# A change to a kernel

A Trainium2 kernel in raw Bass. Each change is traced through the code before it is run; then its result is given, and at the end why.

## The inputs

From the reference program:

~~~python
kernel_name = 'mk_gps_d1_gnn_r8_8e0326'
~~~

The reference program's inputs, by name, type and shape:

~~~text
x: float32 [384, 1024]
src: int32 [6528]
dst: int32 [6528]
edge_type_5: int32 [6528]
L0_gnn_edge_type_weights: float32 [4]
L0_gnn_wq: float32 [1024, 1024]
L0_gnn_bq: float32 [1024]
L0_gnn_wk: float32 [1024, 1024]
L0_gnn_bk: float32 [1024]
L0_gnn_wv: float32 [1024, 1024]
L0_gnn_bv: float32 [1024]
L0_gnn_wiq: float32 [1024, 1024]
L0_gnn_biq: float32 [1024]
L0_gnn_wik: float32 [1024, 1024]
L0_gnn_bik: float32 [1024]
L0_gnn_wiv: float32 [1024, 1024]
L0_gnn_biv: float32 [1024]
L0_gnn_wo: float32 [1024, 1024]
L0_gnn_bo: float32 [1024]
L0_mix_Wqkv: float32 [1024, 3072]
L0_mix_W1: float32 [64, 64]
L0_mix_b1: float32 [64]
L0_mix_W2: float32 [64, 1]
L0_mix_b2: float32 [1]
L0_mix_Wout: float32 [1024, 1024]
L0_mix_bout: float32 [1024]
L0_ffn_q_node_w: float32 [15, 1024]
L0_ffn_q_node_b: float32 [15]
L0_ffn_q_w1: float32 [16, 1024, 64]
L0_ffn_q_b1: float32 [16, 64]
L0_ffn_q_w2: float32 [16, 64, 1024]
L0_ffn_q_b2: float32 [16, 1024]
L0_ffn_k_node_w: float32 [15, 1024]
L0_ffn_k_node_b: float32 [15]
L0_ffn_k_w1: float32 [16, 1024, 64]
L0_ffn_k_b1: float32 [16, 64]
L0_ffn_k_w2: float32 [16, 64, 1024]
L0_ffn_k_b2: float32 [16, 1024]
L0_ffn_v_node_w: float32 [15, 1024]
L0_ffn_v_node_b: float32 [15]
L0_ffn_v_w1: float32 [16, 1024, 64]
L0_ffn_v_b1: float32 [16, 64]
L0_ffn_v_w2: float32 [16, 64, 1024]
L0_ffn_v_b2: float32 [16, 1024]
~~~

## The kernel

This version passes the check below. Parts that the changes do not touch are left out, as marked.

~~~python
from contextlib import ExitStack
import concourse.bass as bass
from concourse import mybir
F32 = mybir.dt.float32
F32R = mybir.dt.float32r
BF16 = mybir.dt.bfloat16
I32 = mybir.dt.int32
ALU = mybir.AluOpType
ACT = mybir.ActivationFunctionType
AX_X = mybir.AxisListType.X
P = 128
N = 384
D = 1024
NT = N // P
KT = D // P
MB = 256
GROUPS = D // MB
# ... lines 18 to 21 left out
LEAVES = 16
# ... lines 23 to 31 left out
U_FFN = U_OUT + 2 * GROUPS
UNITS = U_FFN + 6 * GROUPS
U_SORT = U_FFN + GROUPS
U_DEEP = U_FFN + 2
U_STAGE = [U_SORT + GROUPS * s for s in range(5)]
U_FIRST, U_SECOND = [U_STAGE[0], U_STAGE[3]], [U_STAGE[1], U_STAGE[2], U_STAGE[4]]
BRANCH = (1, 0, 2)
# ... lines 39 to 44 left out
def w_slot(n):
    return n % 4 if n >= U_SORT else n % 2
def raw_slot(n):
# ... lines 48 to 53 stand in the diff
WO_END = (1, 4, 7, 8)
PRE = LN_FILLS
class Index:
    def __init__(self, base, it=None, step=0):
        self.base, self.it, self.step = base, it, step
    def __add__(self, k):
        return Index(self.base + k, self.it, self.step)
    def value(self, times=1, plus=0):
        fixed = self.base * times + plus
        return fixed if self.it is None else self.it * (self.step * times) + fixed
    def slot(self, k):
        assert self.step % k == 0
        return self.base % k
    def turn(self, k):
        assert self.step % k == 0
        return Index(self.base // k, self.it, self.step // k)
class Steps:
    def __init__(self, eng, sem):
        self.eng, self.sem, self.n, self.it, self.per = eng, sem, 0, None, 0
    def begin(self, it, per):
        self.base, self.it, self.per = self.n, it, per
    def end(self, turns):
        assert self.n - self.base == self.per, (self.n - self.base, self.per)
        self.n, self.it = self.base + self.per * turns, None
    def done(self, ins):
        self.n += 1
        ins.then_inc(self.sem, 1)
        self.eng.wait_ge(self.sem, self.n if self.it is None else self.it * self.per + self.n)
def fill_of(n):
    late = n.base >= U_FFN
# ... lines 84 to 89 stand in the diff
T_MIX0 = 0
def t_mix(g, k):
# ... lines 92 to 118 left out
KEY_SPLIT = KEY_TILES // 2
PR = 6
TTR_START = 3.0e38
def program(nc, x, wstream, ecols, erows, pp_in, table, w1m, w2m, bo, bout, nodes, leaf_b, krow, xn, x1d, hs, yq, yv, out):
    with ExitStack() as ctx:
        def sb(name, shape, dt):
            return ctx.enter_context(nc.sbuf_tensor(name, shape, dt))
        def region(name, kib, *layouts):
            made = []
            for layout in layouts:
                with ExitStack() as s:
                    made.append([s.enter_context(nc.sbuf_tensor(n, sh, dt)) for n, sh, dt in layout])
            sb(name, [P, int(kib * 256)], F32)
            return made
        def sem(name):
            return ctx.enter_context(nc.semaphore(name))
# ... lines 135 to 137 left out
        act3 = [P, KT, N]
        T_X, T_Q, T_K, T_V = 0, KT, 2 * KT, 3 * KT
        slots01, pad, tile8 = 2 * KT * MB, 1024, KT * N
# ... lines 141 to 148 stand in the diff
                [("hi_to_pad", [P, slots01], F32), ("w1_raw", [P, 3 * DH], F32), ("w1_hi", [P, 3 * DH], F32R),
                 ("w1_lo", [P, 3 * DH], F32R), ("row_e", [HG, N], F32)],
                [("hi_to_pad2", [P, slots01], F32), ("mask01", [P, 2, N], F32)],
                [("hi_to_v", [P, to_v], F32), ("mask0", [P, NT, N], F32), ("diag", [P, 2, P], F32),
                 ("erow_i", [P, 2, ET], I32), ("erow", [P, 2, ET], F32)],
                [("hi_to_k3", [P, to_k], F32), ("key_a", [P, 4 * KEY_SPLIT * P], F32)],
                [("hi_to_x2", [P, to_x], F32), ("oTm_hi", act3, F32R), ("oTg_hi", act3, F32R), ("y_acc", [P, NT, D], F32),
                 ("node_raw", [P, KT, 48], F32), ("node_both", [P, KT, 96], F32R),
                 ("neg_leaf", [P, D], BF16), ("nsel", [P, N], BF16), ("h_tmp", [P, N], F32),
                 ("dec", [P, NT, 3, LEAVES], F32), ("lev1", [P, NT * 3, 2], F32), ("lev2", [P, NT * 3, 4], F32),
# ... lines 159 to 176 stand in the diff
                [("lo_to_x", [P, to_x], F32), ("act_lo", [P, 4 * KT, N], F32R)],
# ... lines 178 to 181 left out
                [("lo_to_v_half", [P, to_v + tile8 // 2], F32), ("ecol_i", [P, 3, ET], I32), ("ecol", [P, 3, ET], F32),
                 ("ekey", [P, ET], F32), ("edup", [P, ET], F32), ("etmp", [P, ET], F32), ("tri", [P, P], F32), ("junk", [P, 4, P], BF16)],
# ... lines 184 to 190 stand in the diff
        xg = [xg01[:, 0, :], xg01[:, 1, :], xg2[:, :]]
        raws = [raw[:, 0, :], raw[:, 1, :], raw2[:, :], raw3[:, :]]
        w4_hi_half, w4_lo_half = (a[:, :, :].rearrange("p a b -> p (a b)").rearrange("p (q m) -> p q m", m=512)
# ... lines 194 to 205 stand in the diff
        selT = [selT_k, selT_q, selT_v]
        v_hi, v_lo = v_st[:, :, :, 0, :], v_st[:, :, :, 1, :]
# ... lines 208 to 211 left out
        (x_sb,), (p_ring, pT_hi, pT_lo), (xT_hi, xT_lo, h_nat), (y_ring2,) = region(
            "region_x", 18, [("x_sb", [P, NT, D], F32)],
# ... lines 214 to 223 stand in the diff
        rowneg, rowsum, rowinv, halfb2 = (small[:, c:c + 1] for c in range(42, 46))
# ... lines 225 to 229 left out
        def bank(name):
            return ctx.enter_context(nc.psum_tensor(name, [P, 512], F32))
        with ExitStack() as alias:
            y_bank = alias.enter_context(nc.psum_tensor("y_bank", [P, 2 * NT, 512], F32))
        s_bank = [bank(f"s_bank{i}") for i in range(3)]
        t_bank = [bank(f"t_bank{i}") for i in range(2)]
# ... lines 236 to 241 stand in the diff
        resid_in = sem("resid_in")
        w1_in, node_in = sem("w1_in"), sem("node_in")
        table_set, table_in, edge_out = sem("table_set"), sem("table_in"), sem("edge_out")
        raw_in = [sem(f"raw_in{s}") for s in range(4)]
        consts_ready = sem("consts_ready")
        w_hi_ready, w_lo_ready, w_lo_pool = sem("w_hi_ready"), sem("w_lo_ready"), sem("w_lo_pool")
# ... lines 248 to 274 left out
        b_in, b_hi, b_lo = ([sem(f"{n}{k}") for k in range(5)] for n in ("b_in", "b_hi", "b_lo"))
        b1_masked = {k: sem(f"b1_masked{k}") for k in (0, 3)}
        route_set, sort_set, counts_ready, counted = sem("route_set"), sem("sort_set"), sem("counts_ready"), sem("counted")
        selx_ready, oh_ready, meta_ready = sem("selx_ready"), sem("oh_ready"), sem("meta_ready")
        inv_full, idx_ready, rows_ready = sem("inv_full"), sem("idx_ready"), sem("rows_ready")
        rows_filled, xn_out, x1_out, x1_in = sem("rows_filled"), sem("xn_out"), sem("x1_out"), sem("x1_in")
        xg_in = [sem(f"xg_in{t}") for t in range(NT)]
        x_full, x_a, x_v = sem("x_full"), sem("x_a"), sem("x_v")
        xT_hi_ready, xT_ready, sw_ready = sem("xT_hi_ready"), sem("xT_ready"), sem("sw_ready")
        st_full, st_done = sem("st_full"), sem("st_done")
        hn_out, hw_in = sem("hn_out"), sem("hw_in")
        hn_full, hn_ready = sem("hn_full"), sem("hn_ready")
        h_full, h_ready = sem("h_full"), sem("h_ready")
        hT_full, hT_hi_ready, hT_ready = sem("hT_full"), sem("hT_hi_ready"), sem("hT_ready")
        y_full, y_act, y_dve = sem("y_full"), sem("y_act"), sem("y_dve")
# ... lines 290 to 295 left out
        dve_step, act_step, pool_step = sem("dve_step"), sem("act_step"), sem("pool_step")
# ... lines 297 to 308 stand in the diff
        def _(sp):
            for t in range(NT):
                sp.dma_start(x_sb[:, t, :], x[t * P:(t + 1) * P, :]).then_inc(x_in[t], 16)
            for s in range(2):
                sp.dma_start(raw[:, s, :], wstream[s]).then_inc(raw_in[s], 16)
# ... lines 314 to 341 left out
        def _(pool):
# ... lines 343 to 445 left out
            def bias_rows(k):
                raw_b, _, base = bias_at[k]
# ... lines 448 to 458 left out
            nc.gpsimd.affine_select(out=neg_leaf[:, :], in_=neg_leaf[:, :], compare_op=ALU.is_ge, fill=0.0,
                                    base=DH - 1, pattern=[[-1, D]], channel_multiplier=DH).then_inc(leaf_ready, 1)
# ... lines 461 to 466 stand in the diff
                                    pattern=[[1, P]], channel_multiplier=-1).then_inc(route_set, 1)
            def mask_b1(k):
                raw_b, _, base = bias_at[k]
                at = raw_b[base:base + LEAVES, :]
# ... lines 471 to 473 left out
                nc.gpsimd.affine_select(out=at, in_=at, compare_op=ALU.is_ge, fill=-BIG,
                                        base=DH - 1, pattern=[[-1, D]], channel_multiplier=DH).then_inc(b1_masked[k], 1)
                pool.wait_ge(b1_masked[k], 1)
            def store_x(t):
                rows = slice(t * P, (t + 1) * P)
                pool.wait_ge(ln_v, 2 * (NT + t) + 1)
                pool.dma_start(x1d[rows, :], x1[:, t, :]).then_inc(x1_out, 16)
                pool.wait_ge(ln_a, NT + t + 1)
                pool.dma_start(xn[rows, :], nat[:, t, :]).then_inc(xn_out, 16)
            def at_rows(ints, t):
                return bass.IndirectOffsetOnAxis(ap=ints[:, t:t + 1], axis=0)
            def gather_x(ints):
# ... lines 486 to 491 stand in the diff
            store_x(1)
            pool.wait_ge(wo_full, WO_END[-1])
            nc.gpsimd.iota(iota[:, :], [[1, N]], 0, 0, True).then_inc(sort_set, 1)
            nc.gpsimd.iota(meta[:, :, 0], [[0, NT]], 0, 1, True).then_inc(sort_set, 1)
            nc.gpsimd.iota(meta[:, :, 1], [[P, NT]], 0, 0, True).then_inc(sort_set, 1)
            nc.gpsimd.memset(selx[:, :, :], 0.0).then_inc(sort_set, 1)
            store_x(2)
            pool.wait_ge(xn_out, 16 * NT)
# ... lines 500 to 514 stand in the diff
                pool.wait_ge(y_act, NT + t + 1)
                pool.wait_ge(y_dve, NT + t + 1)
                pool.dma_start(yq[t * P:(t + 1) * P, :], y_rows[1][t]).then_inc(yq_out, 16)
            pool.wait_ge(yq_out, 16 * NT)
            for t in range(NT):
# ... lines 520 to 525 stand in the diff
                    pool.dma_start(yv[half][t * P:(t + 1) * P, :], y_rows[2][t][:, half * 512:(half + 1) * 512]) \
# ... lines 527 to 535 left out
        def _(act):
# ... lines 537 to 540 left out
            def split_hi(n):
                s, to = raw_slot(n.base), w_slot(n.base)
                act.wait_ge(raw_in[s], 16 * raw_turn(n.base))
                if n.it is None and U_OUT + 6 <= n.base <= U_FFN:
                    act.wait_ge(wo_full, WO_END[n.base - U_OUT - 6])
                elif n.it is None and n.base >= U_SORT:
                    stage, u = divmod(n.base - U_SORT, GROUPS)
                    if stage == 0:
                        act.wait_ge(g_full, fill_of(n + -1).value() if u < 2 else OUT_FILL0)
                    elif stage in (1, 4):
                        act.wait_ge(h_full, PAIRS * (stage // 4) + u + NT)
                    else:
# ... lines 553 to 558 stand in the diff
                    f = fill_of(n) + m
# ... lines 560 to 813 left out
            def leaf_hi(k):
                raw_b, to, base = bias_at[k]
                at = slice(base, base + LEAVES)
                if k in b1_masked:
                    act.wait_ge(b1_masked[k], 1)
                else:
                    act.wait_ge(b_in[k], 32 if k == 5 else 16)
                if k == 4:
                    act.wait_ge(y_full, 2 * (PAIRS + NT))
                nc.scalar.activation(to[at, :], raw_b[at, :], ACT.Copy).then_inc(b_hi[k], 1)
# ... lines 824 to 826 left out
            def take_x(c):
                if c == 0:
                    act.wait_ge(x1_out, 16 * NT)
                if c == 2 * NT:
                    act.wait_ge(xT_ready, PAIRS)
                t = c % (2 * NT) // 2
                act.wait_ge(x_full, c + 1)
                src = t_bank[0] if c < 2 * NT else g_bank[1]
                nc.scalar.activation(xrows[:, 0:4, t * P:(t + 1) * P], src[:, :].rearrange("p (k n) -> p k n", n=P),
                                     ACT.Copy).then_inc(x_a, 1)
            def window(i):
# ... lines 838 to 850 stand in the diff
                nc.scalar.activation(hq_win[:, 2 * c:2 * c + n, :],
                                     s_bank[c][:, 0:n * MB].rearrange("p (t m) -> p t m", m=MB),
                                     ACT.Copy).then_inc(hn_ready, 1)
            def take_h(i):
# ... lines 855 to 861 stand in the diff
                    act.wait_ge(y_full, 2 * (i - PAIRS + 1))
                nc.scalar.activation(hT_hi[:, i % PAIRS, :, :], o_bank[:, 0:MB].rearrange("p (c n) -> p c n", n=P),
                                     ACT.Copy).then_inc(hT_hi_ready, 1)
            def take_y(b, t):
# ... lines 866 to 868 left out
                nc.scalar.activation(y_rows[b][t][:, 512:1024], y_bank[:, 2 * t + 1, :], ACT.Copy).then_inc(y_act, 1)
            def take_back(d):
                t, j = divmod(d % (2 * NT), 2)
                if d == 2 * NT:
                    act.wait_ge(w_lo_ready, lo_turn(U_SECOND[2] + 1) + 1)
                act.wait_ge(bt_full, d + 1)
                to, src = (kf_hi, t_bank[d % 2]) if d < 2 * NT else (qf_hi, g_bank[1])
                nc.scalar.activation(to[:, 4 * j:4 * j + 4, t * P:(t + 1) * P],
                                     src[:, :].rearrange("p (k n) -> p k n", n=P), ACT.Copy).then_inc(bt_hi, 1)
            act.wait_ge(bias_zeroed, 2)
# ... lines 879 to 888 stand in the diff
            split_hi(Index(U_SORT))
            take_x(2)
            window(0)
# ... lines 892 to 897 stand in the diff
            split_hi(Index(U_SORT + 2))
# ... lines 899 to 914 stand in the diff
                for b in ((0, 1), (2,))[f]:
                    u0 = U_SECOND[b]
                    for p in range(PAIRS):
# ... lines 918 to 925 left out
                        if b < 2 and p >= NT:
                            split_hi(Index(u0 + GROUPS + p - NT))
                        if (b, p) == (0, 2):
# ... lines 929 to 938 stand in the diff
                            take_y(b, p - NT)
# ... lines 940 to 967 left out
        def _(dve):
# ... lines 969 to 1334 left out
            for a in range(1, 4):
                w = 2 ** a
                pair = level[a][:, :, :].rearrange("p q (i c) -> p q i c", c=2)
# ... lines 1338 to 1354 left out
            def leaf_lo(k):
                raw_b, to, base = bias_at[k]
                at, low_at = slice(base, base + LEAVES), slice(base + 32, base + 32 + LEAVES)
                dve.wait_ge(b_hi[k], 1)
# ... lines 1359 to 1365 stand in the diff
            V.memset(lower[:, :, 0:1], 0.0)
# ... lines 1367 to 1392 left out
            def groups():
                V.tensor_scalar(pidx[:, :], steps[:, 0:PAIRS], 1.0 / P, None, ALU.mult)
                for f in range(3):
                    last = V.tensor_tensor(groupf[:, f * PAIRS:(f + 1) * PAIRS, 0:GROUPS - 1],
                                           starts[:, f:f + 1, 1:GROUPS].to_broadcast([P, PAIRS, GROUPS - 1]),
                                           steps[:, 1:PAIRS + 1, None].to_broadcast([P, PAIRS, GROUPS - 1]), ALU.is_lt)
# ... lines 1399 to 1412 stand in the diff
                own.done(V.tensor_tensor(vhigh[:, :], vhigh[:, :], vmid[:, :], ALU.add))
                V.tensor_copy(meta[:, :, 2], vhigh[:, :])
                V.tensor_tensor(meta[:, :, 3], rank_of[:, 2, :], vhigh[:, :], ALU.subtract).then_inc(meta_ready, 1)
            def inverse_of(n, at, ints):
                dve.wait_ge(inv_full, min(n, 1) + 1)
                own.done(V.reduce_sum(idxf[:, n, :], s_bank[2][:, at:at + 2 * NT].rearrange("p (s c) -> p s c", c=2), AX_X))
                V.tensor_copy(ints, idxf[:, n, :]).then_inc(idx_ready, 1)
# ... lines 1420 to 1430 left out
            def take_x(c):
                if c == 1:
                    dve.wait_ge(x1_out, 16 * NT)
                if c == 2 * NT + 1:
                    dve.wait_ge(xT_hi_ready, PAIRS)
                t = c % (2 * NT) // 2
                dve.wait_ge(x_full, c + 1)
                src = t_bank[1] if c < 2 * NT else g_bank[1]
                V.tensor_copy(xrows[:, 4:8, t * P:(t + 1) * P], src[:, :].rearrange("p (k n) -> p k n", n=P)).then_inc(x_v, 1)
            def window(i):
# ... lines 1441 to 1447 stand in the diff
                p = i % PAIRS
                V.tensor_tensor(hT_lo[:, p, :, :], o_bank[:, 0:MB].rearrange("p (c n) -> p c n", n=P), hT_hi[:, p, :, :],
                                ALU.subtract).then_inc(hT_ready, 1)
            def take_y(b, t):
# ... lines 1452 to 1454 left out
                V.tensor_copy(y_rows[b][t][:, 0:512], y_bank[:, 2 * t, :]).then_inc(y_dve, 1)
            def take_back(d):
# ... lines 1457 to 1459 left out
                at, cols = slice(4 * j, 4 * j + 4), slice(t * P, (t + 1) * P)
# ... lines 1461 to 1475 left out
            inverse_of(1, 80, idx_v)
            inverse_of(2, 72, at_v)
# ... lines 1478 to 1487 stand in the diff
            take_x(3)
            first_linear(3, (0,))
            window(0)
# ... lines 1491 to 1511 stand in the diff
                    u0 = U_SECOND[b]
                    for p in range(PAIRS):
# ... lines 1514 to 1523 left out
                        if (b, p) == (0, 2):
# ... lines 1525 to 1534 stand in the diff
                            take_y(b, p - NT)
# ... lines 1536 to 1546 left out
            def take_last(t):
                dve.wait_ge(t_hi, hi_turn(T_FFN0 + t) + 1)
                at = slice(t * P, (t + 1) * P)
# ... lines 1550 to 1574 left out
        def _(pe):
            mm = nc.tensor.matmul
            def product(out, pairs):
                todo = [(a[i], b[j]) for a, b in pairs for i, j in ((0, 0), (0, 1), (1, 0))]
# ... lines 1579 to 2002 left out
            def x_T(c):
                t, j = divmod(c % (2 * NT), 2)
                if j == 0:
                    pe.wait_ge(xg_in[t], 16 * (c // (2 * NT) + 1))
                if c == 0:
                    taken(fill_of(Index(U_FFN + 1)))
                if 2 <= c < 2 * NT:
                    pe.wait_ge((x_a, x_v)[j], c // 2)
                if c == 2 * NT:
                    pe.wait_ge(h_ready, PAIRS)
                if c > 2 * NT:
                    pe.wait_ge((x_v, x_a)[j], (c + j) // 2)
                turn(xg[t], t, j, t_bank[j] if c < 2 * NT else g_bank[1]).then_inc(x_full, 1)
# ... lines 2016 to 2048 left out
            for u in range(1, GROUPS):
# ... lines 2050 to 2055 left out
                def in_first(m, k):
# ... lines 2057 to 2066 left out
                    if (u, m, k) == (2, 1, 2):
# ... lines 2068 to 2071 left out
                        inverse_perm(1, 72, slice(2, 4)).then_inc(inv_full, 1)
# ... lines 2073 to 2078 left out
                        sel_T(2)
                    if (u, m) == (3, 1) and k in (1, 2):
# ... lines 2081 to 2096 stand in the diff
                    pe.wait_ge(hw_in, 16)
                    src = hq_win[:, p, :]
                else:
                    pe.wait_ge(h_ready, PAIRS * (f // 2) + p + 1)
# ... lines 2101 to 2108 left out
            def q_hidden_rows():
                for c in range(2):
# ... lines 2111 to 2113 left out
                    for t in ((0, 1), (2,))[c]:
                        for m in range(2):
                            at = (t - 2 * c) * MB + m * P
                            last = nc.tensor.transpose(s_bank[c][:, at:at + P], hc[:, m, t * P:(t + 1) * P], ident[:, :])
                    last.then_inc(hn_full, 1)
            def first_pair(i, between):
                f, p = divmod(i, PAIRS)
                if p < GROUPS:
                    pe.wait_ge(w_hi_ready, U_FIRST[f] + p + 1)
                if i < 2:
                    taken(Index(OUT_FILL0 - 1 + i))
# ... lines 2125 to 2147 stand in the diff
                        pe.wait_ge(s, NT * (b - 1) + t + 1)
# ... lines 2149 to 2159 stand in the diff
                if t == 0:
                    pe.wait_ge(b_lo[(1, 2, 4)[b]], 1)
# ... lines 2162 to 2164 left out
            def second_pair(b, p, between):
# ... lines 2166 to 2169 left out
                pe.wait_ge(hT_ready, PAIRS * b + p + 1)
                for half in range(2):
# ... lines 2172 to 2178 stand in the diff
                            last = mm(out, x[:, p, c, :], w, start=False, stop=True, skip_group_check=True)
                    last.then_inc(y_full, 1)
                    between(half)
            for f in range(2):
                i0 = PAIRS * f
# ... lines 2184 to 2192 left out
                for b in ((0, 1), (2,))[f]:
                    for p in range(PAIRS):
                        def in_pair(half):
                            if (p, half) == (0, 0):
# ... lines 2197 to 2204 stand in the diff
            def last_scores(t, between=None):
# ... lines 2206 to 2208 left out
                pe.wait_ge((y_dve, y_act, y_dve)[t], 2 * NT + (1, 1, 2)[t])
# ... lines 2210 to 2336 left out
~~~

## The check

Each version is built for the chip and then run in the instruction-level simulator with its race detector on. The run must end, and the outputs must be finite and agree with the reference within bounds. A version can fail by a data race, a semaphore race, a deadlock, NaN or inf, wrong values, a read of memory that it has not written, or a refusal by the build. The simulator fills memory that was never written with NaN and refuses most reads of bytes that still belong to an earlier tile.

## Change 1, to the kernel above

~~~diff
--- before.py
+++ after.py
@@ -48,6 +48,7 @@
     return n % 2 if n < U_DEEP else (n - U_DEEP) % 4
 def raw_turn(n):
     return sum(raw_slot(u) == raw_slot(n) for u in range(n)) + 1
+HI_ON_POOL = [U_SECOND[b] + u for b in (0, 2) for u in range(2)]
 def lo_turn(n):
     return sum((u in ON_POOL) == (n in ON_POOL) for u in range(n))
 LN_FILLS = 2 * NT
@@ -84,6 +85,7 @@
     return Index(2 * n.base + PRE + (LN_FILLS - 2 * GROUPS if late else 0), n.it, 2 * n.step)
 OUT_FILL0 = fill_of(Index(U_SORT)).value()
 PAIRS = NT + GROUPS - 1
+MOVING = PAIRS - 2
 ROWS = PAIRS * P
 LAST = ((0, 0), (1, 0), (0, 1), (1, 1), (2, 0), (2, 1))
 FILL_AT = U_K0 + 8
@@ -141,8 +143,8 @@
         to_x, to_q, to_k, to_v = (slots01 + pad + i * tile8 for i in range(4))
         (w4_hi,), (_, act_hi), (_, w1_raw, w1_hi, w1_lo, row_e), (_, mask01), (_, mask0, diag, erow_i, erow), (_, key_a), \
             (_, oTm_hi, oTg_hi, y_acc, node_raw, node_both, neg_leaf, nsel, h_tmp, dec, lev1, lev2, lev3, sel,
-             counts, before, rowf, starts, groupf, pidx, groupc, tilef, gapped, gapf, vhigh, vmid, ones_b, tri_b), \
-            (_, hq_win, iota, idxf, meta, selT_q), (_, raw2, xg2), (vf_hi, _, pTf_hi, _, kf_hi, qf_hi, hT_hi, hT_lo), (_, pf_ring) = region(
+             counts, before, rowf, starts, groupf, pidx, chosen, places, digits, sums, gapped, gapf, vhigh, vmid, ones_b, tri_b), \
+            (_, hq_win, iota, idxf, meta, selT_q, selW2), (_, raw2, xg2), (vf_hi, _, pTf_hi, _, kf_hi, qf_hi, hT_hi, hT_lo), (_, pf_ring) = region(
                 "region_hi", 68,
                 [("w4_hi", [P, 4 * KT, MB], F32R)],
                 [("hi_to_x", [P, to_x], F32), ("act_hi", [P, 4 * KT, N], F32R)],
@@ -159,18 +161,19 @@
                  ("lev3", [P, NT * 3, 8], F32), ("sel", [P, NT * 3, LEAVES], F32),
                  ("counts", [P, NT * 3, 2, GROUPS], BF16), ("before", [P, NT * 3, GROUPS], F32),
                  ("rowf", [P, NT * 3], F32), ("starts", [P, 3, GROUPS], F32), ("groupf", [P, 3 * PAIRS, GROUPS], F32),
-                 ("pidx", [P, PAIRS], F32), ("groupc", [P, 3 * PAIRS], F32), ("tilef", [P, 3 * PAIRS], F32),
+                 ("pidx", [P, PAIRS], F32), ("chosen", [P, 2, 3, PAIRS], F32), ("places", [P, 3, MOVING], F32),
+                 ("digits", [P, 2, 3, MOVING], F32), ("sums", [P, 2], F32),
                  ("gapped", [P, NT, GROUPS], F32), ("gapf", [P, NT], F32), ("vhigh", [P, NT], F32), ("vmid", [P, NT], F32),
                  ("ones_b", [P, P], BF16), ("tri_b", [P, P], BF16)],
                 [("hi_to_q", [P, to_q], F32), ("hq_win", [P, PAIRS, MB], F32), ("iota", [P, N], F32),
-                 ("idxf", [P, 3, NT], F32), ("meta", [P, NT, 4], BF16), ("selT_q", [P, NT, P], F32R)],
+                 ("idxf", [P, 3, NT], F32), ("meta", [P, NT, 4], BF16), ("selT_q", [P, NT, P], F32R), ("selW2", [P, P], F32R)],
                 [("hi_to_k2", [P, to_k], F32), ("raw2", [P, KT * MB], F32), ("xg2", [P, D], F32)],
                 [("vf_hi", [P, NT, D], F32R), ("rest_of_slots01", [P, slots01 + pad - NT * D], F32), ("pTf_hi", [P, NT, N], F32R),
                  ("rest_of_x_hi", [P, (KT - NT) * N], F32), ("kf_hi", act3, F32R), ("qf_hi", act3, F32R),
                  ("hT_hi", [P, PAIRS, 2, P], F32R), ("hT_lo", [P, PAIRS, 2, P], F32R)],
                 [("hi_past_pTf", [P, to_x + NT * N], F32), ("pf_ring", [P, NT, N], F32)])
         (w4_lo,), (_, act_lo), (_, hid, w2bd, eidx, ew), (_, mask2, rinv), \
-            (_, key_b), (_, ecol_i, ecol, ekey, edup, etmp, tri, junk), (_, oTm_lo, oTg_lo, bo_b, bout_b), (_, hc, oh, selx), (_, raw3, b_raw1), \
+            (_, key_b), (_, ecol_i, ecol, ekey, edup, etmp, tri, junk), (_, oTm_lo, oTg_lo, bo_b, bout_b), (_, hc, oh, selx), (_, win2_hi, win2_lo), (_, raw3, b_raw1), (_, win2v_lo), \
             (vf_lo, _, pTf_lo, _, kf_lo, qf_lo, xg01, selT_k, selT_v, selW) = region(
                 "region_lo", 68,
                 [("w4_lo", [P, 4 * KT, MB], F32R)],
@@ -184,7 +187,9 @@
                 [("lo_to_x2", [P, to_x], F32), ("oTm_lo", act3, F32R), ("oTg_lo", act3, F32R), ("bo_b", [P, D], F32),
                  ("bout_b", [P, D], F32)],
                 [("lo_to_q", [P, to_q], F32), ("hc", [P, 2, N], F32), ("oh", [P, 3, NT, N], BF16), ("selx", [P, NT * 3, P], BF16)],
+                [("lo_to_w2", [P, to_q + 2 * N], F32), ("win2_hi", [P, KT, P], F32R), ("win2_lo", [P, KT, P], F32R)],
                 [("lo_to_k2", [P, to_k], F32), ("raw3", [P, KT * MB], F32), ("b_raw1", [P, D], F32)],
+                [("lo_to_k4", [P, to_k + KT * MB], F32), ("win2v_lo", [P, KT, P], F32R)],
                 [("vf_lo", [P, NT, D], F32R), ("rest_of_slots01_lo", [P, slots01 + pad - NT * D], F32), ("pTf_lo", [P, NT, N], F32R),
                  ("rest_of_x_lo", [P, (KT - NT) * N], F32), ("kf_lo", act3, F32R), ("qf_lo", act3, F32R),
                  ("xg01", [P, 2, D], F32), ("selT_k", [P, NT, P], F32R), ("selT_v", [P, NT, P], F32R), ("selW", [P, 2, P], F32R)])
@@ -194,12 +199,12 @@
                                   for a in (w4_hi, w4_lo))
         w_hi, w_lo = ([a[:, s * KT:(s + 1) * KT, :] for s in range(4)] for a in (w4_hi, w4_lo))
         mask8 = [mask01[:, 0, :], mask01[:, 1, :], mask2[:, :]]
-        (q_st, q_lo, k_st, v_st), (x1, b2_st, b1_st, b_raw0), (xrows,) = region(
+        (q_st, q_lo, k_st, v_st), (x1, b2_st, b1_st, b_raw0), (xrows, _, win2v_hi) = region(
                 "region_heads", 24,
                 [("q_st", [P, 2, 2, N], F32R), ("q_lo", [P, 2, 2, N], F32R), ("k_st", [P, 2, 2, N], F32R),
                  ("v_st", [P, NT, HG, 2, DH], F32R)],
                 [("x1", [P, NT, D], F32), ("b2_st", [P, D], F32R), ("b1_st", [P, D], F32R), ("b_raw0", [P, D], F32)],
-                [("xrows", act3, F32)])
+                [("xrows", act3, F32), ("heads_to_raw", [P, 2 * D], F32), ("win2v_hi", [P, KT, P], F32R)])
         b1_by_group = b1_st[:, :].rearrange("p (g m) -> p g m", m=MB)
         node_hi, node_lo = node_both[:, :, 0:48], node_both[:, :, 48:96]
         bias_at = [(b_raw0, b1_st, 0), (b_raw1, b2_st, 0), (b_raw0, b2_st, 64), (b_raw1, b1_st, 64), (b_raw0, b2_st, 64)]
@@ -214,10 +219,13 @@
             [("p_ring", [P, PR, N], F32), ("pT_hi", [P, NT, N], F32R), ("pT_lo", [P, NT, N], F32R)],
             [("xT_hi", [P, 2, KT, P], F32R), ("xT_lo", [P, 2, KT, P], F32R), ("h_nat", [P, 2, MB], F32)],
             [("y_ring2", [P, NT, D], F32)])
+        win_hi, win_lo = ([[a[:, 0, :, :], a[:, 1, :, :], b[:, :, :]] for b in two]
+                          for a, two in ((xT_hi, (win2_hi, win2v_hi)), (xT_lo, (win2_lo, win2v_lo))))
+        win_sel = [[selW[:, 0, :], selW[:, 1, :], b] for b in (selW2[:, :], selT_k[:, 0, :])]
         y_rows = [[y_ring[:, t, :] for t in range(NT)], xg, [y_ring2[:, t, :] for t in range(NT)]]
-        route = sb("route", [P, 5 * NT + 6 * PAIRS], I32)
+        route = sb("route", [P, 5 * NT + 2], I32)
         idx_k, idx_v, at_v, gap_q, rank_q = (route[:, NT * i:NT * i + NT] for i in range(5))
-        group_of, tile_of = (route[:, 5 * NT + 3 * PAIRS * i:5 * NT + 3 * PAIRS * (i + 1)] for i in range(2))
+        packed = route[:, 5 * NT:5 * NT + 2]
         small = sb("small", [P, 160], F32)
         nbias, esum, rsum = small[:, 0:PR], small[:, PR:2 * PR], small[:, 2 * PR:3 * PR]
         alpha, nalpha = small[:, 18:30], small[:, 30:42]
@@ -236,6 +244,7 @@
         g_bank = [bank(f"g_bank{i}") for i in range(2)]
         o_bank = bank("o_bank")
         tri_bank = s_bank[2][:, 0:P]
+        h_bank = [[g_bank[f], g_bank[1 - f], s_bank[2]] for f in range(2)]
         wo_bank = [s_bank, [t_bank[0], t_bank[1], o_bank]]
         ln_bank = [[g_bank, s_bank[1:3], t_bank], [g_bank, s_bank[1:3], g_bank]]
         x_in, small_in = [sem(f"x_in{t}") for t in range(NT)], sem("small_in")
@@ -297,12 +306,16 @@
         block = ctx.enter_context(nc.Block())
         def flat(a):
             return a.rearrange("p a b -> p (a b)")
-        def tile_at(tile, f, p):
+        def load_packed(engine, which):
+            return nc.values_load(packed[0:1, which:which + 1], engines=(engine,), min_val=0, max_val=4 ** (3 * MOVING) - 1,
+                                  skip_runtime_bounds_check_because="twelve digits of two bits")
+        def digit(value, f, p, most):
+            return nc.s_assert_within((value >> (2 * (MOVING * f + p - 1))) & 3, 0, most,
+                                      skip_runtime_bounds_check_because="the sort clamps each digit")
+        def tile_at(tiles, f, p):
             if p in (0, PAIRS - 1):
-                at = slice(0, P) if p == 0 else slice((NT - 1) * P, N)
-            else:
-                at = bass.ds(tile[PAIRS * (f + 1) + p] * P, P)
-            return at, at
+                return slice(0, P) if p == 0 else slice((NT - 1) * P, N)
+            return bass.ds(digit(tiles, f + 1, p, NT - 1) * P, P)
         def next_bias(col, s, it):
             return Index(col + 2, it, 4) if s == 0 else Index(col + 4, it, C_ZERO - (col + 4))
         @block.sync
@@ -461,6 +474,9 @@
             nc.gpsimd.memset(nsel[:, :], 0.0).then_inc(leaf_ready, 1)
             for i in range(PAIRS + 1):
                 nc.gpsimd.memset(steps[:, i:i + 1], float(i * P)).then_inc(route_set, 1)
+            for f in range(3):
+                for i in range(MOVING):
+                    nc.gpsimd.memset(places[:, f, i:i + 1], float(4 ** (MOVING * f + i))).then_inc(route_set, 1)
             nc.gpsimd.memset(ones_b[:, :], 1.0).then_inc(route_set, 1)
             own.done(nc.gpsimd.memset(tri_b[:, :], 1.0))
             nc.gpsimd.affine_select(out=tri_b[:, :], in_=tri_b[:, :], compare_op=ALU.is_gt, fill=0.0, base=0,
@@ -486,6 +502,12 @@
                 for t in range(NT):
                     nc.gpsimd.indirect_dma_start(xg[t], None, xn, at_rows(ints, t), bounds_check=N - 1,
                                                  oob_is_err=False).then_inc(xg_in[t], 16)
+            def split_hi(n):
+                stage, u = divmod(n - U_SORT, GROUPS)
+                pool.wait_ge(raw_in[raw_slot(n)], 16 * raw_turn(n))
+                pool.wait_ge(h_full, PAIRS * (stage // 4) + u + NT)
+                pool.wait_ge(w_hi_ready, n)
+                nc.gpsimd.tensor_copy(flat(w_hi[w_slot(n)][:, :, :]), raws[raw_slot(n)]).then_inc(w_hi_ready, 1)
             mask_b1(0)
             mask_b1(3)
             store_x(0)
@@ -500,15 +522,17 @@
             pool.wait_ge(idx_ready, 1)
             gather_x(idx_k)
             pool.wait_ge(idx_ready, 4)
-            pool.wait_ge(x_full, 2 * NT)
-            gather_x(idx_v)
             pool.wait_ge(rows_filled, 16)
             pool.wait_ge(hn_ready, 2)
             for t in range(NT):
                 nc.gpsimd.indirect_dma_start(hs, at_rows(gap_q, t), hq_win[:, t, :], None, bounds_check=ROWS - 1,
                                              oob_is_err=False).then_inc(hn_out, 16)
+            split_hi(HI_ON_POOL[0])
             pool.wait_ge(hn_out, 16 * NT)
             pool.dma_start(hq_win[:, :, :], hs.rearrange("(s p) m -> p s m", p=P)).then_inc(hw_in, 16)
+            split_hi(HI_ON_POOL[1])
+            pool.wait_ge(x_full, 2 * NT)
+            gather_x(idx_v)
             pool.wait_ge(b_lo[2], 1)
             bias_rows(4)
             for t in range(NT):
@@ -520,6 +544,8 @@
                 pool.wait_ge(bt_full, 2 * t + 2)
                 nc.gpsimd.indirect_dma_start(y_ring[:, t, :], None, yq, at_rows(rank_q, t), bounds_check=N - 1,
                                              oob_is_err=False).then_inc(back_in[t], 16)
+                if t:
+                    split_hi(HI_ON_POOL[1 + t])
             for t in range(NT):
                 for half in range(2):
                     pool.wait_ge((y_dve, y_act)[half], 2 * NT + t + 1)
@@ -553,6 +579,8 @@
                         act.wait_ge(y_full, 2 * (PAIRS * (stage - 2) + u + NT))
                 elif not (n.it is None and n.base < 2):
                     act.wait_ge(g_full, fill_of(n + -1).value())
+                if n.it is None and n.base - 1 in HI_ON_POOL:
+                    act.wait_ge(w_hi_ready, n.base)
                 nc.scalar.activation(flat(w_hi[to][:, :, :]), raws[s], ACT.Copy).then_inc(w_hi_ready, 1)
             def take_T(n, hi, tile, bias, func=ACT.Identity, tiles=(0, 1), banks=g_bank):
                 for m in tiles:
@@ -838,13 +866,17 @@
                 f, p = divmod(i, PAIRS)
                 if i == 0:
                     act.wait_ge(st_done, 2)
-                if i >= 2:
-                    act.wait_ge(h_full, i - 1)
+                if i == 2:
+                    act.wait_ge(st_full, NT)
+                if i == PAIRS + 2:
+                    act.wait_ge(b_lo[4], 1)
+                if i >= NT:
+                    act.wait_ge(h_full, i - 2)
                 act.wait_ge(x_a, NT * f + min(p, NT - 1) + 1)
                 act.wait_ge(x_v, NT * f + min(p, NT - 1) + 1)
-                at, sel_at = tile_at(tile, f, p)
-                nc.scalar.activation(xT_hi[:, i % 2, :, :], xrows[:, :, at], ACT.Copy).then_inc(xT_hi_ready, 1)
-                nc.scalar.activation(selW[:, i % 2, :], flat(selT[2 * f][:, :, :])[:, sel_at], ACT.Copy).then_inc(sw_ready, 1)
+                at = tile_at(tiles, f, p)
+                nc.scalar.activation(win_hi[f][p % 3], xrows[:, :, at], ACT.Copy).then_inc(xT_hi_ready, 1)
+                nc.scalar.activation(win_sel[f][p % 3], flat(selT[2 * f][:, :, :])[:, at], ACT.Copy).then_inc(sw_ready, 1)
             def take_hn(c):
                 act.wait_ge(hn_full, c + 1)
                 n = 2 - c
@@ -855,7 +887,7 @@
                 if i >= 2:
                     act.wait_ge(hT_full, i - 1 + PAIRS * (i // PAIRS))
                 act.wait_ge(h_full, i + 1)
-                nc.scalar.activation(h_nat[:, i % 2, :], g_bank[(i + i // PAIRS) % 2][:, 0:MB], ACT.Relu).then_inc(h_ready, 1)
+                nc.scalar.activation(h_nat[:, i % 2, :], h_bank[i // PAIRS][i % PAIRS % 3][:, 0:MB], ACT.Relu).then_inc(h_ready, 1)
             def take_hT(i):
                 act.wait_ge(hT_full, i + 1)
                 if i >= PAIRS:
@@ -879,10 +911,9 @@
             leaf_hi(0)
             split_hi(Index(U_FFN + 2))
             split_hi(Index(U_FFN + 3))
+            leaf_hi(1)
             act.wait_ge(rows_ready, 1)
-            _, tile = nc.values_load_multi_w_load_instructions(
-                tile_of[0:1, 0:3 * PAIRS], engines=(mybir.EngineType.Activation,), min_val=0, max_val=NT - 1,
-                skip_runtime_bounds_check_because="the pair's number less its group's")
+            tiles = load_packed(mybir.EngineType.Activation, 1)
             take_sel(0, selT_k, s_bank[0])
             take_sel(1, selT_v, s_bank[1])
             take_x(0)
@@ -892,6 +923,7 @@
             take_sel(2, selT_q, s_bank[0])
             take_x(4)
             window(1)
+            window(2)
             split_hi(Index(U_SORT + 1))
             take_hn(0)
             take_hn(1)
@@ -899,16 +931,12 @@
             for f in range(2):
                 i0, n0 = PAIRS * f, U_FIRST[f]
                 for p in range(PAIRS):
-                    if 0 < p < PAIRS - 1:
-                        window(i0 + p + 1)
+                    if p < PAIRS - 2 and p + f:
+                        window(i0 + p + 2)
                     if p + f == 1:
                         split_hi(Index(n0 + 3))
-                    if p in (NT, PAIRS - 1):
-                        split_hi(Index(n0 + GROUPS + p // 4))
                     if p:
                         take_hT(2 * i0 + p - 1)
-                    if p == 2:
-                        leaf_hi((1, 4)[f])
                     if f == 1:
                         take_back(p)
                     take_h(i0 + p)
@@ -929,10 +957,12 @@
                             leaf_hi(2)
                         if (b, p) == (1, 1):
                             leaf_hi(3)
+                        if (b, p) == (1, 4):
+                            leaf_hi(4)
                         if b == 2:
                             take_back(2 * NT + p)
-                        elif p < NT and (p + b) % 2 == 0:
-                            take_x(2 * NT + NT * b + p)
+                        elif (b, p) in ((0, 1), (0, 3), (1, 1)):
+                            take_x(2 * NT + {(0, 1): 0, (0, 3): 2, (1, 1): 4}[b, p])
                         if b == 1 and NT <= p < PAIRS - 1:
                             window(PAIRS + p - NT)
                         if p >= NT:
@@ -1359,7 +1389,7 @@
                 V.tensor_tensor(to[low_at, :], raw_b[at, :], to[at, :], ALU.subtract).then_inc(b_lo[k], 1)
             by_group = sel[:, :, :].rearrange("p q (u c) -> p q u c", c=GROUPS)
             members, lower = counts[:, :, 0, :], counts[:, :, 1, :]
-            dve.wait_ge(route_set, PAIRS + 3)
+            dve.wait_ge(route_set, PAIRS + 3 + 3 * MOVING)
             dve.wait_ge(sel_ready, 1)
             own.done(V.reduce_sum(before[:, :, :], by_group, AX_X))
             own.done(V.tensor_copy(members, before[:, :, :]))
@@ -1399,14 +1429,16 @@
                 own.done(last)
                 own.done(V.reduce_sum(groupf[:, :, GROUPS - 1:GROUPS], groupf[:, :, 0:GROUPS - 1], AX_X))
                 for f in range(3):
-                    last = V.scalar_tensor_tensor(groupc[:, f * PAIRS:(f + 1) * PAIRS], pidx[:, :], float(1 - NT),
+                    last = V.scalar_tensor_tensor(chosen[:, 0, f, :], pidx[:, :], float(1 - NT),
                                                   groupf[:, f * PAIRS:(f + 1) * PAIRS, GROUPS - 1], ALU.add, ALU.max)
                 own.done(last)
-                V.tensor_copy(group_of, groupc[:, :])
-                own.done(V.tensor_tensor(tilef[:, :].rearrange("p (f i) -> p f i", f=3),
-                                         pidx[:, None, :].to_broadcast([P, 3, PAIRS]),
-                                         groupc[:, :].rearrange("p (f i) -> p f i", f=3), ALU.subtract))
-                V.tensor_copy(tile_of, tilef[:, :]).then_inc(rows_ready, 1)
+                own.done(V.tensor_tensor(chosen[:, 1, :, :], pidx[:, None, :].to_broadcast([P, 3, PAIRS]),
+                                         chosen[:, 0, :, :], ALU.subtract))
+                for a in range(2):
+                    last = V.tensor_tensor(digits[:, a, :, :], chosen[:, a, :, 1:1 + MOVING], places[:, :, :], ALU.mult)
+                own.done(last)
+                own.done(V.reduce_sum(sums[:, :], digits[:, :, :, :].rearrange("p a f i -> p a (f i)"), AX_X))
+                V.tensor_copy(packed, sums[:, :]).then_inc(rows_ready, 1)
             def v_places():
                 own.done(V.tensor_scalar(vhigh[:, :], rank_of[:, 2, :], 128.0, 128.0, ALU.is_ge, ALU.mult))
                 own.done(V.tensor_scalar(vmid[:, :], rank_of[:, 2, :], 256.0, 128.0, ALU.is_ge, ALU.mult))
@@ -1441,7 +1473,7 @@
                 f, p = divmod(i, PAIRS)
                 dve.wait_ge(x_v, NT * f + min(p, NT - 1) + 1)
                 dve.wait_ge(xT_hi_ready, i + 1)
-                V.tensor_tensor(xT_lo[:, i % 2, :, :], xrows[:, :, tile_at(tile, f, p)[0]], xT_hi[:, i % 2, :, :],
+                V.tensor_tensor(win_lo[f][p % 3], xrows[:, :, tile_at(tiles, f, p)], win_hi[f][p % 3],
                                 ALU.subtract).then_inc(xT_ready, 1)
             def take_hT(i):
                 dve.wait_ge(hT_hi_ready, i + 1)
@@ -1478,10 +1510,9 @@
             first_linear(2, (0,))
             one_hot(0)
             q_places()
+            leaf_lo(1)
             dve.wait_ge(rows_ready, 1)
-            _, tile = nc.values_load_multi_w_load_instructions(
-                tile_of[0:1, 0:3 * PAIRS], engines=(mybir.EngineType.DVE,), min_val=0, max_val=NT - 1,
-                skip_runtime_bounds_check_because="the pair's number less its group's")
+            tiles = load_packed(mybir.EngineType.DVE, 1)
             first_linear(2, (1,))
             take_x(1)
             split_lo(Index(U_SORT))
@@ -1491,21 +1522,20 @@
             take_x(5)
             first_linear(3, (1,))
             window(1)
+            window(2)
             split_lo(Index(U_SORT + 1))
             split_lo(Index(U_SORT + 2))
             for f in range(2):
                 i0, n0 = PAIRS * f, U_FIRST[f]
                 for p in range(PAIRS):
-                    if 0 < p < PAIRS - 1:
-                        window(i0 + p + 1)
+                    if p < PAIRS - 2 and p + f:
+                        window(i0 + p + 2)
                     if p + f == 1:
                         split_lo(Index(n0 + 3))
                     if p in (NT, PAIRS - 1):
                         split_lo(Index(n0 + GROUPS + p // 4))
                     if p:
                         take_hT(2 * i0 + p - 1)
-                    if p == 2:
-                        leaf_lo((1, 4)[f])
                     if f == 1:
                         take_back(p)
                 for b in ((0, 1), (2,))[f]:
@@ -1525,10 +1555,12 @@
                             leaf_lo(2)
                         if (b, p) == (1, 1):
                             leaf_lo(3)
+                        if (b, p) == (1, 4):
+                            leaf_lo(4)
                         if b == 2:
                             take_back(2 * NT + p)
-                        elif p < NT and (p + b) % 2 == 1:
-                            take_x(2 * NT + NT * b + p)
+                        elif (b, p) in ((0, 2), (1, 0), (1, 2)):
+                            take_x(2 * NT + {(0, 2): 1, (1, 0): 3, (1, 2): 5}[b, p])
                         if b == 1 and NT <= p < PAIRS - 1:
                             window(PAIRS + p - NT)
                         if p >= NT:
@@ -2081,16 +2113,11 @@
                         x_T(k + 3)
                 gemm_T(n, act_hi, act_lo, after=leaf_mask, between=in_first, free=fill_of(n).value() if u == 1 else None)
             pe.wait_ge(rows_ready, 1)
-            _, group = nc.values_load_multi_w_load_instructions(
-                group_of[0:1, 0:3 * PAIRS], engines=(mybir.EngineType.PE,), min_val=0, max_val=GROUPS - 1,
-                skip_runtime_bounds_check_because="a count of three comparisons")
-            _, tile = nc.values_load_multi_w_load_instructions(
-                tile_of[0:1, 0:3 * PAIRS], engines=(mybir.EngineType.PE,), min_val=0, max_val=NT - 1,
-                skip_runtime_bounds_check_because="the pair's number less its group's")
+            groups, tiles = (load_packed(mybir.EngineType.PE, which) for which in range(2))
             def w_at(a, f, p, per, k):
                 if p in (0, PAIRS - 1):
                     return a[:, (p and GROUPS - 1) * per + k, :]
-                return a[:, bass.ds(group[PAIRS * f + p] * per + k, 1), :].rearrange("p a n -> p (a n)")
+                return a[:, bass.ds(digit(groups, f, p, GROUPS - 1) * per + k, 1), :].rearrange("p a n -> p (a n)")
             def hidden_T(i):
                 f, p = divmod(i, PAIRS)
                 if f == 1:
@@ -2125,23 +2152,27 @@
                 elif i == PAIRS:
                     pe.wait_ge(x_a, 2 * NT)
                     pe.wait_ge(x_v, 2 * NT)
+                elif i == 2:
+                    pe.wait_ge(idx_ready, 4)
                 elif i == PAIRS + 1:
                     pe.wait_ge(y_act, 2 * NT)
+                elif i == PAIRS + 2:
+                    pe.wait_ge(y_dve, NT + 2)
                 else:
-                    pe.wait_ge(h_ready, i - 1)
+                    pe.wait_ge(h_ready, i - 2)
                 pe.wait_ge(xT_ready, i + 1)
-                out = g_bank[(i + f) % 2][:, 0:MB]
-                todo = [(x, w4_hi, k) for k in range(KT) for x in (xT_hi, xT_lo)] + [(xT_hi, w4_lo, k) for k in range(KT)]
+                out = h_bank[f][p % 3][:, 0:MB]
+                todo = [(x, w4_hi, k) for k in range(KT) for x in (win_hi, win_lo)] + [(win_hi, w4_lo, k) for k in range(KT)]
                 for c, (x, w, k) in enumerate(todo):
                     if w is w4_lo and k == 0 and p < GROUPS:
                         unit_ready(Index(U_FIRST[f] + p))
-                    mm(out, x[:, i % 2, k, :], w_at(w, f + 1, p, KT, k), start=c == 0, stop=False)
+                    mm(out, x[f][p % 3][:, k, :], w_at(w, f + 1, p, KT, k), start=c == 0, stop=False)
                     if c % 3 == 2:
                         between(c // 3)
                 if p == 0:
                     pe.wait_ge(b_lo[3 * f], 1)
                 pe.wait_ge(sw_ready, i + 1)
-                mm(out, selW[:, i % 2, :], w_at(b1_by_group, f + 1, p, 1, 0), start=False, stop=True).then_inc(h_full, 1)
+                mm(out, win_sel[f][p % 3], w_at(b1_by_group, f + 1, p, 1, 0), start=False, stop=True).then_inc(h_full, 1)
             def begin_rows(b, t):
                 if b:
                     for s in (y_dve, y_act):
@@ -2149,11 +2180,10 @@
                 if (b, t) == (0, 0):
                     pe.wait_ge(hn_ready, 2)
                 if (b, t) == (0, 1):
-                    pe.wait_ge(idx_ready, 4)
+                    pe.wait_ge(h_ready, PAIRS)
                     pe.wait_ge(x_a, NT)
                 if (b, t) == (0, 2):
                     pe.wait_ge(x_v, NT)
-                    pe.wait_ge(h_ready, PAIRS - 1)
                 if b == 2 and t:
                     pe.wait_ge(bt_ready, 2 * NT)
                     pe.wait_ge(h_ready, 2 * PAIRS)
@@ -2172,7 +2202,7 @@
                     if p in (0, PAIRS - 1):
                         out = y_bank[:, (p and 2 * NT - 2) + half, :]
                     else:
-                        out = y_bank[:, bass.ds(tile[PAIRS * BRANCH[b] + p] * 2 + half, 1), :].rearrange("p a n -> p (a n)")
+                        out = y_bank[:, bass.ds(digit(tiles, BRANCH[b], p, NT - 1) * 2 + half, 1), :].rearrange("p a n -> p (a n)")
                     for c in range(2):
                         hi, lo = (w_at(a, BRANCH[b], p, 4, 2 * c + half) for a in (w4_hi_half, w4_lo_half))
                         for x, w in ((hT_hi, hi), (hT_lo, hi), (hT_hi, lo)):
@@ -2197,8 +2227,8 @@
                                 hidden_T(PAIRS * (b + 1) - 1)
                             if b == 0 and half == 0 and p:
                                 hidden_T(PAIRS + p - 1)
-                            if b < 2 and p < NT and half == 1:
-                                x_T(2 * NT + NT * b + p)
+                            if (b == 0 and 0 < p <= NT or b == 1 and p < NT) and half == 1:
+                                x_T(2 * NT + (p - 1 if b == 0 else NT + p))
                             if b == 2 and half == 1:
                                 back_T(2 * NT + p)
                         second_pair(b, p, in_pair)
~~~

### Trace

1. Hunks in order.
- `HI_ON_POOL`, `MOVING`: name four weight units and a window count.
- region_hi: `groupc`/`tilef` become `chosen`; `places`, `digits`, `sums` and `selW2` are added.
- region_lo: `win2_hi`, `win2_lo`, `win2v_lo` added. region_heads: `win2v_hi` added.
- `win_hi/win_lo/win_sel`: a ring of three per f. `route` shrinks to 17 words, with `packed` in it.
- `h_bank`: three PSUM banks, adding `s_bank[2]`.
- `load_packed/digit/tile_at`: digits come from one word.
- Pool: memsets of `places`, a `split_hi`, a moved `gather_x(idx_v)`.
- Act/DVE: windows run two ahead; `leaf` 1 and 4 and `take_x` move.
- PE: new bank waits, digits as indices, `x_T` one pair later in b=0.

2. Constants. PAIRS = 3+4-1 = 6, MOVING = 4. `places[f,i] = 4^(4f+i)`, top 4^11. Twelve digits of at most 3 sum to at most 4^12-1 = 16777215, below 2^24, so the fp32 products and `reduce_sum` are exact, and so is the copy to I32. `digits` takes `chosen[..., 1:5]`, and `digit` shifts by 2*(4f+p-1) for p = 1..4: p=1, f=0 gives shift 0, and p=4, f=2 gives 22. `chosen[:,0]` is the old group expression, and `chosen[:,1]` is pidx minus it, as before. `route_set` rises by 12, matching `3 * MOVING`. Each dependent DVE op is closed by `own.done`.

3. Does region_hi still fit 68 KiB = 69632 bytes? Prefix 5120 words, two act3 6144 → 11264, y_acc 3072 → 14336, node_raw 384, node_both 768 → 15488, neg_leaf 512, nsel 192, h_tmp 384 → 16576, dec 144, lev1-3 126, sel 144 → 16990, counts 36, before 36, rowf 9, starts 12, groupf 72, pidx 6 → 17161. Then chosen 36, places 12, digits 24, sums 2 → 17235, gapped 12, three of 3 → 17256, ones_b and tri_b 128 → 17384 words = 69536 bytes. That leaves 96 bytes. `region` does not check a layout against its size, so rounding of each small tensor to 32 bytes would give 17448 words and push `tri_b` 160 bytes into `region_lo`. Whether `nc.sbuf_tensor` rounds is not printed, and the Trainium skill does not say. By the bytes shown it fits; this remains the main open risk.

4. Other layouts. heads: 3072+2048+1024 = 6144 words = 24 KiB exactly, putting `win2v_hi` on `b_raw0`. region_lo: `win2_hi/lo` at 8960..11008 lie on `oh` (8960..10688) and `selx` (10688..11264). `win2v_lo` at 13312..14336 is `b_raw1`. `selW2` ends near 10650, below `raw2` at 11264.

5. Are `oh` and `selx` dead at window(2)? Act has `if i == 2: act.wait_ge(st_full, NT)`, the third sel_T on PE's in-order matmul stream. `inverse_perm(1,...)` precedes `sel_T(2)` in the printed code; other readers are left out. DVE's `win2_lo` write follows `xT_hi_ready`, which follows that wait.

6. Are `b_raw0/b_raw1` dead at window(8)? Act waits `b_lo[4]`, incremented by DVE's `leaf_lo(4)` at (1,4). That follows `leaf_lo(2)` and `leaf_lo(3)` on the in-order DVE. `leaf_hi(4)` waits y_full 18, meaning b=1, p=2 is complete, and precedes act's window(8) in f=1, p=0. `bias_rows(4)` needs `b_lo[2]`, which does not need leaf 4. No cycle is visible. `leaf_hi(1)` moves earlier and waits `b_in[1]`; its DMA's place on Pool is left out.

7. Window ring. Issued: 0, 1, 2 before the loop; f=0, p=1,2,3 gives 3,4,5; b=1, p=3,4 gives 6,7; f=1, p=0..3 gives 8..11. Window i waits h_full i-2, thus pair i-3 is done: window 3 waits 1, window 6 waits 4 (pair 3 used xT[0]), window 11 waits 9 (pair 8). `win_sel[1][2]` overwrites `selT_k[:,0,:]`; window 8 waits `b_lo[4]` and so y_full 18, after every f=0 sel use. `qf_lo` over `win2v_lo` is written only for d≥6, from transposes that PE issues after all first pairs.

8. PSUM ring. f=0 uses g0, g1, s2. Pair 2 waits `idx_ready, 4`, the same count that formerly released this bank to y rows. Pair 3 waits h_ready 1 and pair 5 waits 3, freeing s2. `y_bank` covers s0,s1,s2,t0,t1,g0. Row (0,1) includes s2 and waits `h_ready, PAIRS`, covering pair 5; g0's last pair is 3. In f=1, pair 6 uses g1 after x_a and x_v reach 6. Pair 7 uses g0 = y bank 5, t=2, act's half: y_act 6. Pair 8 uses s2 = y bank 2, t=1, DVE's half: y_dve 5. All counts match, so no two engines meet in one of these banks.

9. `x_T`. PE sends c=6,7,8 at (0,1..3), then 9,10,11 at (1,0..2). Act takes 6 at (0,1), 8 at (0,3), 10 at (1,1). DVE takes 7 at (0,2), 9 at (1,0), 11 at (1,2). x_T(7) waits x_a 4: c = 0,2,4,6. x_T(8) waits x_v 4: 1,3,5,7. x_T(6) waits h_ready 6, so g1 is free. Act's take 6 waits xT_ready 6, so xrows is no longer read.

10. `w_hi_ready` now gets Pool's increments for the `HI_ON_POOL` units among act's. Pool waits `w_hi_ready >= n`, so all n earlier units are in. Act waits `n.base` where the previous unit is on Pool, so no act increment can stand in for Pool's. For U_SORT+4, act's U_SORT+3 is issued at f=0, p=1. h_full 3 then means pairs 0 to 2, the ones that can read slot 0, are finished with it, and `unit_ready` before pair 0's w4_lo products means the lo-split of slot 0 has read w_hi too.

11. Does Pool block? It waits hn_ready 2 (act's take_hn precedes its loop), h_full 3, issues hq_win, waits h_full 4, then gathers idx_v. x_T(6), the first user, comes in second pairs. PE cannot need U_SECOND[0] before pair 2 is complete. In the back loop, t=1 waits bt_full 4 then h_full 9, and t=2 waits bt_full 6 then h_full 10. back_T 0..5 run in f=1 and do not need these units. No cycle is found. The Pool copy is SBUF to SBUF with one input, legal for GpSimd; its F32R output has the same tile dtype as act's copy.

12. Weighing. The counts and slots close everywhere they are printed. The riskiest new access is window(2) writing `win2_hi/lo` over `oh` and `selx`, closed by `act.wait_ge(st_full, NT)`. The residual risks are the 96-byte margin in region_hi, where padding would show as a race on `tri_b` against `w4_lo`, and the hidden place of the bias 1 load. A pass is the more likely outcome, with moderate confidence.

Verdict before the run: it passes the check (chance of passing: 62 in 100).

### Result

The version failed with a data race.

~~~text
RaceCondition: Single-core race (core 0)
WRITE(tri_b) without proper synchronization with prior op READ(w4_lo) which is PE instruction #3082, but this WRITE is only synchronized with PE instructions through #2984.
Prior Instruction I-7486 :  PE Matmult out=[dt.float32@s_bank2_set:[[512, 128], [1, 512]]] in=[dt.float32r@w4_lo_set:[[8192, 128], [1, 512]], dt.float32r@oTg_hi_set+256:[[3072, 128], [1, 128]]] start_tensor_calc=False stop_tensor_calc=False tile_size=(128, 128) tile_position=(0, 0) 
Current Instruction I-600 :  PL Memset out=[dt.bfloat16@tri_b_set:[[128, 128], [1, 128]]] mode=Const constant=16256  update:S[pool_step]++1
~~~

## Trying a fix

Step 3 found this fault: its padded total, 17448 words against 17408, is real. The Pool memset I-600 of `tri_b` therefore reaches `w4_lo`, which PE's matmul I-7486 reads. The layout must shed 40 padded words: `digits` (24) can reuse dead `groupf`, and `places` (16) space freed by `route`.

~~~diff
--- before.py
+++ after.py
@@ -144,5 +144,5 @@
         (w4_hi,), (_, act_hi), (_, w1_raw, w1_hi, w1_lo, row_e), (_, mask01), (_, mask0, diag, erow_i, erow), (_, key_a), \
             (_, oTm_hi, oTg_hi, y_acc, node_raw, node_both, neg_leaf, nsel, h_tmp, dec, lev1, lev2, lev3, sel,
-             counts, before, rowf, starts, groupf, pidx, chosen, places, digits, sums, gapped, gapf, vhigh, vmid, ones_b, tri_b), \
+             counts, before, rowf, starts, groupf, pidx, chosen, sums, gapped, gapf, vhigh, vmid, ones_b, tri_b), \
             (_, hq_win, iota, idxf, meta, selT_q, selW2), (_, raw2, xg2), (vf_hi, _, pTf_hi, _, kf_hi, qf_hi, hT_hi, hT_lo), (_, pf_ring) = region(
                 "region_hi", 68,
@@ -162,6 +162,5 @@
                  ("counts", [P, NT * 3, 2, GROUPS], BF16), ("before", [P, NT * 3, GROUPS], F32),
                  ("rowf", [P, NT * 3], F32), ("starts", [P, 3, GROUPS], F32), ("groupf", [P, 3 * PAIRS, GROUPS], F32),
-                 ("pidx", [P, PAIRS], F32), ("chosen", [P, 2, 3, PAIRS], F32), ("places", [P, 3, MOVING], F32),
-                 ("digits", [P, 2, 3, MOVING], F32), ("sums", [P, 2], F32),
+                 ("pidx", [P, PAIRS], F32), ("chosen", [P, 2, 3, PAIRS], F32), ("sums", [P, 2], F32),
                  ("gapped", [P, NT, GROUPS], F32), ("gapf", [P, NT], F32), ("vhigh", [P, NT], F32), ("vmid", [P, NT], F32),
                  ("ones_b", [P, P], BF16), ("tri_b", [P, P], BF16)],
@@ -227,4 +226,6 @@
         idx_k, idx_v, at_v, gap_q, rank_q = (route[:, NT * i:NT * i + NT] for i in range(5))
         packed = route[:, 5 * NT:5 * NT + 2]
+        places = sb("places", [P, 3, MOVING], F32)
+        digits = groupf[:, 0:6, :].rearrange("p (a f) i -> p a f i", a=2)
         small = sb("small", [P, 160], F32)
         nbias, esum, rsum = small[:, 0:PR], small[:, PR:2 * PR], small[:, 2 * PR:3 * PR]
~~~

With 32-byte rounding the layout now ends at exactly 17408 words. `route` and `places` together take 40 words where the old `route` took 56. `groupf` is last read for `chosen[:, 0]`, closed by `own.done` before `digits` is written; a left-out later reader is unlikely. The larger risk is a second fault, hidden so far, in the new window rings, PSUM ring or Pool copies, whose counts close in the printed lines. A pass is likelier than not. Chance of passing: 66 in 100.

The patched version passed the check.

The run confirms that shrinking the layout removed the race on `tri_b`, though the patched version was not run on a chip. It is a cure: no wait was added, and all packed digits stay. It leaves no spare word in that `region_hi` layout, and `digits` now needs `GROUPS` to equal `MOVING`. That `groupf` is "dead" has support in the printed lines, but for the left-out ones it was a guess. `region` still lacks a size comparison.

## Why change 1 failed

The deciding rule is that unordered accesses by two engines to shared bytes race where one of them is a write, which comes from the message; the Trainium skill's page on the architecture's big picture also calls unsynced concurrent access to the same memory a real hazard. `region` places each layout and then reserves `int(kib * 256)` words without comparing the two. The rounding to 32 bytes is inferred from the results, not printed.

Before the change only the sizes protected these lines: `groupc` and `tilef` took 48 rounded words, and with them the whole layout filled the reserve exactly. The four new tensors take 88, so the end of `tri_b` lies 40 words past the reserve, on `w4_lo`.

A chip with these addresses could read 1.0 patterns as low weight parts. Not run.

The trace in hindsight. Step 3 computed both totals and then settled with "By the bytes shown it fits", without testing exact packing against the old layout. That conclusion, and the 96 bytes it left over, were false. The rounded sum with `groupc` and `tilef` in place of the four new tensors gives 17408 words, exactly `"region_hi", 68`. Exact packing would give 17346 words, leaving 62 unused. That coincidence points to rounding, and to no room for another 40 words.

Step 12 named the right pair, `tri_b` against `w4_lo`, yet ranked a pass above it. Its other candidate, the place of the bias 1 load, is not the reported fault, and the patched version passes with that load untouched.

To carry over. When small tensors are added to a hand-overlaid region whose reserve is not checked against its layouts, sum the old and new layouts both exactly and rounded to 32 bytes per tensor. If the new rounded sum exceeds the reserve, the end of the layout lies on the next region, and accesses by two engines to the shared bytes, one of them a write, must be ordered or they race. An old rounded sum that equals the reserve is a sign that the rounding is real and that no word is spare.
